# A change to a kernel

A Trainium2 kernel in raw Bass. Each change is traced through the code before it is run; then its result is given, and at the end why.

## The inputs

From the reference program:

~~~python
kernel_name = 'mk_xattn_ffn_d1_seqx_r2_16bc8c'
~~~

The reference program's inputs, by name, type and shape:

~~~text
x: float32 [4, 1024, 1024]
ctx_2048: float32 [4, 1024, 1024]
L0_ffn_pweight: float32 [1024, 1024, 4]
L0_ffn_nweight: float32 [1024, 1024, 4]
L0_ffn_exps: float32 [4]
L0_ffn_bexps: float32 [4]
L0_ffn_mask_weight: float32 [4]
L0_ffn_scale: float32 [1]
L0_ffn_pbias: float32 [1024, 4]
L0_ffn_nbias: float32 [1024, 4]
L0_ffn_biasscale: float32 [1]
~~~

## The kernel

This version passes the check below. Parts that the changes do not touch are left out, as marked.

~~~python
import math
from contextlib import ExitStack
import concourse.bass as bass
from concourse import mybir
ALU = mybir.AluOpType
ACT = mybir.ActivationFunctionType
AX_X = mybir.AxisListType.X
F32 = mybir.dt.float32
F16 = mybir.dt.float16
BF16 = mybir.dt.bfloat16
P = 128
B, SEQ, DM = 4, 1024, 1024
NT = SEQ // P
TILES = B * NT
H, D = 16, 64
KT_N = DM // P
NBITS = 4
EPS = 1e-5
SCALE = D ** -0.5
P_SCALE = 1024.0
MASKED = -1e30
ROUND = 1.5 * 2 ** 23
GROUP = 4
GROUPS = H // GROUP
HPJ = [4, 4, 2, 2, 1, 1, 1, 1]
HEAD_STRIDE = [128, 256, 512, 512, 1024, 1024, 1024, 1024]
V_PLACES, K_PLACES = 10, 9
WCH = 256
NWCH = DM // WCH
CHUNKS = 32
PAIRS = 4
class Job:
    def __init__(self, n, t, q, chunk0):
        self.n, self.t, self.q = n, t, q
        self.i = t % NT
        self.heads = HPJ[self.i]
        self.head0 = q * self.heads
        self.keys = (self.i + 1) * P
        self.par = n % 2
        blocks = self.heads * (self.i + 1)
        count = -(-blocks // 4)
        size = -(-blocks // count)
        self.chunks = [(chunk0 + c, range(size * c, min(size * c + size, blocks))) for c in range(count)]
        self.group = GROUPS * t + self.head0 // GROUP
        self.opens_group = self.head0 % GROUP == 0
        self.closes_group = (self.head0 + self.heads) % GROUP == 0
JOBS, FIRST = [], []
# ... lines 48 to 52 left out
LAST_OF_GROUP = [j.n for j in JOBS if j.closes_group]
def steps(t):
    return FIRST[t + 1] - FIRST[t]
def batch_end(t):
    return FIRST[(t // NT + 1) * NT]
def linear_plan(t):
    n = steps(t) if t < TILES else 0
    if t < 5:
        return []
    if t < 8:
        return [(t - 5, 0, n)]
    if t == 8:
        return [(3, 0, n // 2), (4, n // 2, n // 2)]
    return [(t - 4, 0, n)]
def y_plan(t):
    if t < 4 or t >= TILES:
        return []
    if t < 7:
        return [t - 4]
    if t == 7:
        return [3, 4]
    return [t - 3] + ([t - 2] if t == TILES - 1 else [])
TAIL = TILES - 4
MATMULS = 2 * 3 * KT_N
def matmuls_at(t, s):
    out = []
    for k, s0, n in linear_plan(t):
        if s0 <= s < s0 + n:
            out.append((k, MATMULS * (s - s0) // n, MATMULS * (s - s0 + 1) // n))
    return out
Y_HI, Y_LO = {4: 0, 8: 0, 16: 0}, {4: 1, 8: 2, 16: 2}
C_HI, C_LO = {4: 1, 8: 2, 16: 4}, {4: 2, 8: 4, 16: 6}
Q_STEPS = {4: (0, 1, 2, 3), 8: (1, 2, 4, 6), 16: (3, 5, 8, 11)}
BIAS = {4: 2, 8: 4, 16: 9}
Y_LATE = {0: (10, 12, 14), 4: (12, 13, 14), TILES - 3: (12, 13, 14)}
def q_at(t, s, part):
    if t + 2 >= TILES:
        return False
    late = {5: (6, 7, 9, 11), 6: (6, 7, 9, 11), 7: (6, 7, 9, 11), 8: (1, 2, 3, 3)}
    return s == late.get(t, Q_STEPS[steps(t)])[part]
def y_begun(t, s):
    late = [k for k in late_in(t) if Y_LATE[k][0] == s]
    return late + ([k for k in y_plan(t + 1) if k not in Y_LATE] if s == steps(t) - 1 else [])
def late_in(t):
    return [k for k in y_plan(t) if k in Y_LATE]
def y_at(t, s, part):
    return [k for k in y_plan(t)
            if s == (Y_LATE[k][part] if k in Y_LATE else (Y_HI, Y_LO)[part - 1][steps(t)])]
def weight_step(t, s):
    if t > 4 or (t == 4 and s >= CHUNKS + 2 - 24):
        return None
    return (0, 4, 8, 16, 24)[t] + s
def reached(eng, s, value):
    if value > 0:
        eng.wait_ge(s, value)
def build(nc, x, ctx_in, pweight, nweight, exps, bexps, mask_weight, scale, pbias, nbias, biasscale, out):
# ... lines 109 to 113 left out
    with ExitStack() as stack:
        def sb(name, shape, dt):
            return stack.enter_context(nc.sbuf_tensor(name, shape, dt))
        def sem(name):
            return stack.enter_context(nc.semaphore(name))
        wt = sb("wt", [P, 2, KT_N, DM], F16)
        v16 = sb("v16", [P, V_PLACES, H, 2 * D], F16)
        kt16 = sb("kt16", [P, K_PLACES, H, P], F16)
        ring = sb("ring", [P, NT, DM], F32)
        cin = sb("cin", [P, DM], F32)
        norm32 = sb("norm32", [P, DM], F32)
# ... lines 125 to 132 left out
        y16 = sb("y16", [P, 2, KT_N, P], F16)
        yt = sb("yt", [P, 2, 2 * KT_N, P], F16)
        bias_row = sb("bias_row", [P, DM], F32)
        id32 = sb("id32", [P, P], F32)
# ... lines 137 to 146 left out
        bvec = sb("bvec", [P, 8], F32)
        def as_f32(m, place):
            return m[:, place].rearrange("p h c -> p (h c)").bitcast(F32)
        pairs = [(as_f32(v16, 8), as_f32(v16, 9)), (as_f32(v16, 7), as_f32(kt16, 8)),
                 (as_f32(kt16, 7), as_f32(kt16, 6)), (as_f32(yt, 0), as_f32(yt, 1))]
        w32 = ring[:, 7, :]
        ones32 = y16[:, 0, 0:2, :].bitcast(F32).rearrange("p a b -> p (a b)")
        bits = y16[:, 1, 0, :].bitcast(F32).rearrange("p (a n) -> p a n", a=2)
        bdiag = norm32[:, :].rearrange("p (j q) -> p j q", j=8)
        coef = small[:, 14:18]
        slot = stack.enter_context(nc.psum_tensor("slot", [P, 2, 1024], F32))
        ptb = stack.enter_context(nc.psum_tensor("ptb", [P, 2, 512], F32))
        oacc = stack.enter_context(nc.psum_tensor("oacc", [P, GROUP, 2 * D], F32))
        ffnb = stack.enter_context(nc.psum_tensor("ffnb", [P, 512], F32))
# ... lines 161 to 164 left out
        k_in = [sem(f"k_in{r}") for r in range(2)]
        y_in = [sem(f"y_in{r}") for r in range(2)]
        w_in = [sem(f"w_in{r}") for r in range(PAIRS)]
        wt_in = sem("wt_in")
        out_done = [sem(f"out_done{r}") for r in range(4)]
        small_in = sem("small_in")
        s_done, mx_ready, p_done = sem("s_done"), sem("mx_ready"), sem("p_done")
# ... lines 172 to 175 left out
        y_stats, y_mv, y_rs, y_norm, y_hi, y_lo = (sem("y_" + n) for n in ("stats", "mv", "rs", "norm", "hi", "lo"))
        c_hi, c_lo = sem("c_hi"), sem("c_lo")
        bias_added, ffn_done, res_done = sem("bias_added"), sem("ffn_done"), sem("res_done")
        th_ready, d_ready, w_mul, w_sum, w_hi, w_lo = (
            sem("w_" + n) for n in ("tanh", "diff", "mul", "sum", "hi", "lo"))
        pool_const, coef_tanh, coef_step, bias_step = (
            sem(n) for n in ("pool_const", "coef_tanh", "coef_step", "bias_step"))
        bias_summed, bias_out = sem("bias_summed"), sem("bias_out")
        block = stack.enter_context(nc.Block())
        @block.sync
        def _(sp):
            def load_x(t):
                if t >= NT:
                    sp.wait_ge(out_done[(t - NT) % 4], 16 * ((t - NT) // 4 + 1))
                elif t == 7:
                    sp.wait_ge(w_lo, KT_N)
                sp.dma_start(ring[:, t % NT, :], x_t[t]).then_inc(x_in[t % 4], 16)
            def load_c(t):
                reached(sp, c_lo, t)
                sp.dma_start(cin[:, :], c_t[t]).then_inc(c_in, 16)
            def load_w(w):
                reached(sp, w_sum, w - PAIRS + 1)
                sp.dma_start(pairs[w % PAIRS][0], pw_t[w // NWCH, w % NWCH]).then_inc(w_in[w % PAIRS], 16)
                sp.dma_start(pairs[w % PAIRS][1], nw_t[w // NWCH, w % NWCH]).then_inc(w_in[w % PAIRS], 16)
            def turn_k(t):
                sp.wait_ge(c_lo, t + 1)
                if t >= K_PLACES:
                    sp.wait_ge(s_done, batch_end(t - K_PLACES))
                elif t >= 6:
                    sp.wait_ge(w_sum, CHUNKS)
                sp.dma_start_transpose(kt16[:, t % K_PLACES], v16[:, t % V_PLACES]).then_inc(k_in[t % 2], 16)
            def turn_q(t):
                sp.wait_ge(q_lo, t + 1)
                if t >= 2:
                    sp.wait_ge(s_done, FIRST[t - 1])
                sp.dma_start_transpose(qt[:, t % 2], q16[:, :, :]).then_inc(q_in[t % 2], 16)
            def swap_q(t):
                sp.wait_ge(q_in[t % 2], 16 * (t // 2 + 1))
                sp.dma_start(qs[0:D, t % 2], qt[D:P, t % 2]).then_inc(qs_in[t % 2], 16)
                sp.dma_start(qs[D:P, t % 2], qt[0:D, t % 2]).then_inc(qs_in[t % 2], 16)
            def turn_y(k):
                sp.wait_ge(y_lo, k + 1)
                if k < 2:
                    sp.wait_ge(w_sum, CHUNKS)
                else:
                    sp.wait_ge(ffn_done, 2 * (k - 2) + 2)
                sp.dma_start_transpose(yt[:, k % 2], y16[:, :, :, :].rearrange("p a k c -> p (a k) c")
                                       ).then_inc(y_in[k % 2], 16)
            def turn_w(o):
                sp.wait_ge(w_lo, o + 1)
                dst = wt[:, :, :, o * P:(o + 1) * P].rearrange("p a k c -> p (a k) c")
                sp.dma_start_transpose(dst, y16[:, :, :, :].rearrange("p a k c -> p (a k) c")).then_inc(wt_in, 16)
            def store(k):
                sp.wait_ge(res_done, 2 * k + 2)
                sp.dma_start(out_t[k], ring[:, k % NT, :]).then_inc(out_done[k % 4], 16)
            for at, src in ((0, exps), (4, bexps), (8, mask_weight), (12, scale), (13, biasscale)):
                n = src.shape[0]
                sp.dma_start(small[:, at:at + n], src.rearrange("(a n) -> a n", a=1).to_broadcast([P, n])
                             ).then_inc(small_in, 16)
            for k, src in enumerate((pbias, nbias)):
                sp.dma_start(bits[:, k, :], src.rearrange("(p j) n -> p (j n)", p=P)).then_inc(small_in, 16)
            load_x(0)
            load_c(0)
            load_x(1)
            load_w(0)
            load_x(2)
            load_w(1)
            turn_k(0)
            load_c(1)
            turn_q(0)
            swap_q(0)
            load_w(2)
            turn_k(1)
            load_c(2)
            turn_q(1)
            load_w(3)
            for t in range(TILES):
                n = steps(t)
                for s in range(n):
                    if s == 0:
                        if t >= 6:
                            for k, _, _ in linear_plan(t - 1)[-1:]:
                                store(k)
                        if t + 1 < TILES:
                            swap_q(t + 1)
                        if t == 8:
                            turn_y(4)
                    if s == (0 if 4 < t < 9 else n // 2):
                        ahead = {5: 7, 6: 8, 7: 9, 8: 10}.get(t, t + 3)
                        if t != 4 and ahead < TILES:
                            load_x(ahead)
                    if t == 8 and s == 3:
                        store(3)
                        load_x(11)
                    w = weight_step(t, s)
                    if w is not None:
                        if w >= 1 and w + 3 < CHUNKS:
                            load_w(w + 3)
                        if w >= 5 and w % NWCH == 1:
                            turn_w((w - 5) // NWCH)
                    if s == C_LO[n] and t + 3 < TILES:
                        load_c(t + 3)
                    for k in y_at(t, s, 2):
                        if k not in (4, TILES - 3):
                            turn_y(k)
                    if s == n - 1 and t + 2 < TILES:
                        turn_k(t + 2)
                        turn_q(t + 2)
            turn_y(TILES - 3)
# ... lines 285 to 288 left out
            for r in range(4):
                sp.wait_ge(out_done[r], 16 * TILES // 4)
        @block.tensor
        def _(pe):
            def scores(j):
                i, t = j.i, j.t
                if j.n == 0:
                    pe.wait_ge(bias_out, 2)
                reached(pe, p_done, j.n - 1)
                if j.q == 0:
                    pe.wait_ge(qs_in[t % 2], 32 * (t // 2 + 1))
                    pe.wait_ge(k_in[t % 2], 16 * (t // 2 + 1))
                place0 = t - i
                for hh in range(j.heads):
                    h, base = j.head0 + hh, hh * HEAD_STRIDE[i]
                    first = 0
                    while first <= i:
                        place = (place0 + first) % K_PLACES
                        end = min(i + 1, first // 4 * 4 + 4, first + K_PLACES - place)
                        dst = slot[:, j.par, base + first * P:base + end * P]
                        keys = kt16[:, place:place + end - first, h, :]
                        pe.matmul(dst, qt[:, t % 2, h, :], keys, start=True, stop=False, skip_group_check=True)
                        last = pe.matmul(dst, qs[:, t % 2, h, :], keys, start=False, stop=end <= i,
                                         skip_group_check=True)
                        first = end
                    last = pe.matmul(slot[:, j.par, base + i * P:base + (i + 1) * P], idb[:, :], maskb[:, :],
                                     start=False, stop=True, skip_group_check=True)
                last.then_inc(s_done, 1)
            def transpose_p(j):
                pe.wait_ge(p_done, j.n + 1)
                for c, blocks in j.chunks:
                    reached(pe, lo_done, c - 1)
                    for at, k in enumerate(blocks):
                        last = pe.transpose(ptb[:, c % 2, at * P:(at + 1) * P], p32[:, j.par, k * P:(k + 1) * P],
                                            id32[:, :])
                    last.then_inc(t_done, 1)
            def values(j):
                if j.opens_group:
                    reached(pe, osb_done, j.group)
                pe.wait_ge(lo_done, j.chunks[-1][0] + 1)
                for hh in range(j.heads):
                    h = j.head0 + hh
                    for blk in range(j.i + 1):
                        k = hh * (j.i + 1) + blk
                        cols = slice(k * P, (k + 1) * P)
                        v = v16[:, (j.t - j.i + blk) % V_PLACES, h]
                        pe.matmul(oacc[:, h % GROUP, :], pt_hi[:, j.par, cols], v,
                                  start=blk == 0, stop=False, skip_group_check=True)
                        last = pe.matmul(oacc[:, h % GROUP, 0:D], pt_lo[:, j.par, cols], v[:, 0:D],
                                         start=False, stop=blk == j.i, skip_group_check=True)
                last.then_inc(pv_done, 1)
            def linear(k, m0, m1, spare=None):
                for m in range(m0, m1):
                    half, r = divmod(m, 3 * KT_N)
                    term, kk = divmod(r, KT_N)
                    a, c = ((0, 0), (1, 0), (0, 1))[term]
                    if m == 0:
                        pe.wait_ge(y_in[k % 2], 16 * (k // 2 + 1))
                        if k == 0:
                            pe.wait_ge(wt_in, 16 * KT_N)
                    dst = ffnb[:, :] if spare is None or half == 0 else spare
                    if r == 0 and (spare is None or k > TAIL or half == 0):
                        reached(pe, res_done, 2 * k + half - (k > TAIL))
                    last = pe.matmul(dst, yt[:, k % 2, a * KT_N + kk, :], wt[:, c, kk, half * 512:half * 512 + 512],
                                     start=r == 0, stop=r == 3 * KT_N - 1)
                    if r == 3 * KT_N - 1:
                        last.then_inc(ffn_done, 1)
            pe.wait_ge(pool_const, 9)
            pe.wait_ge(bias_step, 18)
            for j in range(8):
                last = pe.matmul(slot[:, 0, j * P:(j + 1) * P], ones32[:, :], bdiag[:, j, :], start=True, stop=True)
            last.then_inc(bias_summed, 1)
            scores(JOBS[0])
            scores(JOBS[1])
            for j in JOBS:
                if j.n + 2 < len(JOBS):
                    scores(JOBS[j.n + 2])
                if j.n > 1:
                    values(JOBS[j.n - 2])
                transpose_p(j)
                for k, m0, m1 in matmuls_at(j.t, j.q):
                    linear(k, m0, m1)
            values(JOBS[-2])
            values(JOBS[-1])
            pe.wait_ge(p_done, len(JOBS))
            for k in range(TAIL, TILES):
                linear(k, 0, MATMULS, slot[:, 0, 0:512])
        @block.scalar
        def _(act):
            def exponentials(j):
                act.wait_ge(mx_ready, j.n + 1)
                for hh in range(j.heads):
                    base = hh * HEAD_STRIDE[j.i]
                    last = nc.scalar.activation(
                        p32[:, j.par, hh * j.keys:(hh + 1) * j.keys], slot[:, j.par, base:base + j.keys],
                        ACT.Exp, bias=mx[:, j.par, hh:hh + 1], scale=1.0,
                        accum_out=rowsum[:, j.t % 2, j.head0 + hh:j.head0 + hh + 1])
                last.then_inc(p_done, 1)
            def high_parts(j):
                reached(act, pv_done, j.n - 1)
                for c, blocks in j.chunks:
                    act.wait_ge(t_done, c + 1)
                    nc.scalar.activation(pt_hi[:, j.par, P * blocks.start:P * blocks.stop],
                                         ptb[:, c % 2, 0:P * len(blocks)], ACT.Copy, scale=P_SCALE
                                         ).then_inc(hi_done, 1)
            def output(g):
                act.wait_ge(pv_done, LAST_OF_GROUP[g] + 1)
                reached(act, osb_added, g - 1)
                nc.scalar.activation(osb[:, g % 2], oacc[:, :, :], ACT.Copy, scale=1.0 / P_SCALE
                                     ).then_inc(osb_done, 1)
            def q_split(t):
                act.wait_ge(q_norm, t + 1)
                if t > 0:
                    act.wait_ge(q_in[(t - 1) % 2], 16 * ((t - 1) // 2 + 1))
                nc.scalar.copy(q16[:, :, 0:D], norm32[:, :].rearrange("p (h d) -> p h d", d=D)).then_inc(q_hi, 1)
            def c_split(t):
                act.wait_ge(c_in, 16 * (t + 1))
                if t >= V_PLACES:
                    act.wait_ge(pv_done, batch_end(t - V_PLACES))
                elif t >= 7:
                    act.wait_ge(w_sum, CHUNKS)
                nc.scalar.copy(v16[:, t % V_PLACES, :, 0:D], cin[:, :].rearrange("p (h d) -> p h d", d=D)
                               ).then_inc(c_hi, 1)
            def y_split(k):
                act.wait_ge(y_norm, k + 1)
                if k == 0:
                    act.wait_ge(wt_in, 16 * KT_N)
                else:
                    act.wait_ge(y_in[(k - 1) % 2], 16 * ((k - 1) // 2 + 1))
                nc.scalar.copy(y16[:, 0, :, :], norm32[:, :].rearrange("p (k c) -> p k c", c=P)).then_inc(y_hi, 1)
            def weights_high(o):
                act.wait_ge(w_sum, NWCH * (o + 1))
                reached(act, wt_in, 16 * o)
                nc.scalar.copy(y16[:, 0, :, :], w32.rearrange("p (k c) -> p k c", c=P)).then_inc(w_hi, 1)
            def chunk_tanh(w):
                act.wait_ge(w_in[w % PAIRS], 32 * (w // PAIRS + 1))
                for half in pairs[w % PAIRS]:
                    last = nc.scalar.activation(half, half, ACT.Tanh, scale=0.5)
                last.then_inc(th_ready, 1)
            def weights(w):
                if w >= 5 and w % NWCH == 1:
                    weights_high((w - 5) // NWCH)
                if w < CHUNKS:
                    chunk_tanh(w)
            act.wait_ge(small_in, 16 * 7)
            nc.scalar.activation(coef, small[:, 8:12], ACT.Tanh, scale=0.5).then_inc(coef_tanh, 1)
            act.wait_ge(bias_summed, 1)
            nc.scalar.copy(bias_row[:, :].rearrange("p (q j) -> p j q", j=8)[:, 0:4, :],
                           slot[:, 0, 0:512].rearrange("p (j q) -> p j q", j=4)).then_inc(bias_out, 1)
            c_split(0)
            q_split(0)
            c_split(1)
            q_split(1)
            exponentials(JOBS[0])
            exponentials(JOBS[1])
            for j in JOBS:
                t, s = j.t, j.q
                if j.n > 1 and JOBS[j.n - 2].closes_group:
                    output(JOBS[j.n - 2].group)
                high_parts(j)
                if j.n + 2 < len(JOBS):
                    exponentials(JOBS[j.n + 2])
                w = weight_step(t, s)
                if w is not None:
                    weights(w)
                for k in y_at(t, s, 1):
                    y_split(k)
                if s == C_HI[steps(t)] and t + 2 < TILES:
# ... lines 457 to 463 left out
        def _(dve):
            def maxima(j):
                dve.wait_ge(s_done, j.n + 1)
                src = slot[:, j.par, :].rearrange("p (h c) -> p h c", c=HEAD_STRIDE[j.i])
                nc.vector.tensor_reduce(mx[:, j.par, 0:j.heads], src[:, 0:j.heads, 0:j.keys], AX_X, ALU.max,
                                        negate=True).then_inc(mx_ready, 1)
            def low_parts(j):
                for c, blocks in j.chunks:
                    dve.wait_ge(hi_done, c + 1)
                    cols = slice(P * blocks.start, P * blocks.stop)
                    nc.vector.scalar_tensor_tensor(pt_lo[:, j.par, cols], ptb[:, c % 2, 0:P * len(blocks)], P_SCALE,
                                                   pt_hi[:, j.par, cols], ALU.mult, ALU.subtract
                                                   ).then_inc(lo_done, 1)
            def reciprocals(g):
                dve.wait_ge(p_done, LAST_OF_GROUP[g] + 1)
                reached(dve, att_ready, g - 1)
                h0 = GROUP * (g % GROUPS)
                nc.vector.reciprocal(rinv[:, g % 2, :], rowsum[:, g // GROUPS % 2, h0:h0 + GROUP]
                                     ).then_inc(rinv_ready, 1)
# ... lines 483 to 489 left out
            def q_moments(t):
                dve.wait_ge(x_in[t % 4], 16 * (t // 4 + 1))
                moments(0, t, ring[:, t % NT, :], q_stats, q_mv, q_rs)
            def y_moments(k):
                dve.wait_ge(x1_ready, GROUPS * (k + 1))
                moments(1, k, ring[:, k % NT, :], y_stats, y_mv, y_rs)
            def q_split(t):
                dve.wait_ge(q_hi, t + 1)
                nc.vector.tensor_tensor(q16[:, :, D:2 * D], norm32[:, :].rearrange("p (h d) -> p h d", d=D),
                                        q16[:, :, 0:D], ALU.subtract).then_inc(q_lo, 1)
            def c_split(t):
                dve.wait_ge(c_hi, t + 1)
                v = v16[:, t % V_PLACES]
                nc.vector.tensor_tensor(v[:, :, D:2 * D], cin[:, :].rearrange("p (h d) -> p h d", d=D),
                                        v[:, :, 0:D], ALU.subtract).then_inc(c_lo, 1)
            def y_split(k):
                dve.wait_ge(y_hi, k + 1)
                nc.vector.tensor_tensor(y16[:, 1, :, :], norm32[:, :].rearrange("p (k c) -> p k c", c=P),
                                        y16[:, 0, :, :], ALU.subtract).then_inc(y_lo, 1)
            def result(k, half, spare=None):
                if half == 0:
                    dve.wait_ge(bias_added, k + 1)
                dve.wait_ge(ffn_done, 2 * k + half + 1)
                cols = ring[:, k % NT, 512 * half:512 * half + 512]
                src = ffnb[:, :] if spare is None or half == 0 else spare
                nc.vector.tensor_tensor(cols, src, cols, ALU.add).then_inc(res_done, 1)
            def weights_sum(w):
                a = pairs[w % PAIRS][0].rearrange("p (k n) -> p k n", n=NBITS)
                dve.wait_ge(d_ready, w + 1)
                nc.vector.tensor_tensor(a, a, coef.unsqueeze(1).to_broadcast([P, WCH, NBITS]), ALU.mult
                                        ).then_inc(w_mul, 1)
                reached(dve, w_lo, w // NWCH)
                dve.wait_ge(w_mul, w + 1)
                nc.vector.tensor_reduce(w32[:, w % NWCH * WCH:(w % NWCH + 1) * WCH], a, AX_X, ALU.add
                                        ).then_inc(w_sum, 1)
            def weights_low(o):
                dve.wait_ge(w_hi, o + 1)
                nc.vector.tensor_tensor(y16[:, 1, :, :], w32.rearrange("p (k c) -> p k c", c=P), y16[:, 0, :, :],
                                        ALU.subtract).then_inc(w_lo, 1)
            def weights(w):
                if w >= 5 and w % NWCH == 1:
                    weights_low((w - 5) // NWCH)
                if 1 <= w <= CHUNKS:
                    weights_sum(w - 1)
            links = [0]
            def bias_link(ins):
                links[0] += 1
                ins.then_inc(bias_step, 1)
                dve.wait_ge(bias_step, links[0])
            dve.wait_ge(coef_tanh, 1)
            bias_link(nc.vector.tensor_scalar(coef, coef, 0.5, 0.5, ALU.mult, ALU.add))
            bias_link(nc.vector.tensor_tensor(coef, coef, small[:, 0:4], ALU.mult))
            bias_link(nc.vector.tensor_scalar(coef, coef, small[:, 12:13], 0.5, ALU.mult, ALU.mult))
            bias_link(nc.vector.tensor_tensor(bits[:, 0, :], bits[:, 0, :], bits[:, 1, :], ALU.subtract))
            bit = bits[:, 0, :].rearrange("p (j n) -> p j n", n=NBITS)
            bias_link(nc.vector.tensor_scalar(bvec[:, :], bit[:, :, 0], small[:, 4:5], None, ALU.mult))
            for n in range(1, NBITS):
# ... lines 547 to 551 left out
            bias_link(nc.vector.tensor_scalar(bvec[:, :], bvec[:, :], ROUND, 1.0 / levels, ALU.subtract, ALU.mult))
            bias_link(nc.vector.tensor_scalar(bvec[:, :], bvec[:, :], small[:, 13:14], None, ALU.mult))
            assert links[0] == 12
            dve.wait_ge(pool_const, 9)
            for j in range(8):
                ins = nc.vector.tensor_scalar(bdiag[:, j, :], id32[:, :], bvec[:, j:j + 1], None, ALU.mult)
                if j >= 2:
                    ins.then_inc(bias_step, 1)
            dve.wait_ge(bias_summed, 1)
            nc.vector.tensor_copy(bias_row[:, :].rearrange("p (q j) -> p j q", j=8)[:, 4:8, :],
                                  slot[:, 0, 512:1024].rearrange("p (j q) -> p j q", j=4)).then_inc(bias_out, 1)
            q_moments(0)
            c_split(0)
            q_split(0)
            q_moments(1)
            c_split(1)
            q_split(1)
            maxima(JOBS[0])
            maxima(JOBS[1])
            for j in JOBS:
                t, s = j.t, j.q
                if j.n + 2 < len(JOBS):
                    maxima(JOBS[j.n + 2])
                if j.n > 1 and JOBS[j.n - 2].closes_group:
                    reciprocals(JOBS[j.n - 2].group)
                low_parts(j)
                w = weight_step(t, s)
                if w is not None:
                    weights(w)
                for k in y_at(t, s, 2):
                    y_split(k)
                if s == C_LO[steps(t)] and t + 2 < TILES:
# ... lines 584 to 603 left out
        def _(pool):
# ... lines 605 to 617 left out
            def q_prepare(t, y_before):
                deviation(0, t, q_mv, q_rs, 1.0 / SCALE ** 2)
                reached(pool, q_lo, t)
                reached(pool, y_lo, y_before)
                normalise(0, ring[:, t % NT, :], q_norm)
# ... lines 623 to 631 left out
            def add_attention(g):
                pool.wait_ge(osb_done, g + 1)
                reached(pool, x1_ready, g)
                o = osb[:, g % 2]
                nc.gpsimd.tensor_tensor(att[:, :, :], o[:, :, 0:D], o[:, :, D:2 * D], ALU.add).then_inc(osb_added, 1)
                pool.wait_ge(osb_added, g + 1)
                pool.wait_ge(rinv_ready, g + 1)
                nc.gpsimd.tensor_tensor(att[:, :, :], att[:, :, :],
                                        rinv[:, g % 2, :].unsqueeze(2).to_broadcast([P, GROUP, D]),
                                        ALU.mult).then_inc(att_ready, 1)
                pool.wait_ge(att_ready, g + 1)
                c0 = GROUP * D * (g % GROUPS)
                dst = ring[:, g // GROUPS % NT, c0:c0 + GROUP * D]
                nc.gpsimd.tensor_tensor(dst, dst, att[:, :, :].rearrange("p h d -> p (h d)"), ALU.add
                                        ).then_inc(x1_ready, 1)
            def difference(w):
                pool.wait_ge(th_ready, w + 1)
                a, c = pairs[w % PAIRS]
                nc.gpsimd.tensor_tensor(a, a, c, ALU.subtract).then_inc(d_ready, 1)
            nc.gpsimd.memset(id32[:, :], 0.0).then_inc(pool_const, 1)
            nc.gpsimd.memset(idb[:, :], 0.0).then_inc(pool_const, 1)
            nc.gpsimd.memset(maskb[:, :], 0.0).then_inc(pool_const, 1)
            nc.gpsimd.memset(ones32[:, :], 1.0).then_inc(pool_const, 1)
            nc.gpsimd.memset(half_neg[:, :], -0.5).then_inc(pool_const, 1)
            pool.wait_ge(pool_const, 5)
            for m in (id32, idb):
                nc.gpsimd.affine_select(out=m[:, :], in_=m[:, :], compare_op=ALU.not_equal, fill=1.0, base=0,
                                        pattern=[[-1, P]], channel_multiplier=1).then_inc(pool_const, 1)
            nc.gpsimd.affine_select(out=maskb[:, :], in_=maskb[:, :], compare_op=ALU.is_ge, fill=MASKED, base=0,
                                    pattern=[[-1, P]], channel_multiplier=1).then_inc(pool_const, 1)
            nc.gpsimd.memset(rowsum[:, :, :], 1.0).then_inc(pool_const, 1)
            pool.wait_ge(bias_summed, 1)
            q_prepare(0, 0)
            q_prepare(1, 0)
            made, q_made = 0, 2
            for j in JOBS:
                t, s = j.t, j.q
                w = weight_step(t, s)
                if w is not None and w < CHUNKS:
                    difference(w)
                if j.n > 1 and JOBS[j.n - 2].closes_group:
                    add_attention(JOBS[j.n - 2].group)
                if q_at(t, s, 1):
                    q_prepare(t + 2, made)
                    q_made += 1
                for k in y_plan(t):
# ... lines 678 to 689 left out
_INS = ['x', 'ctx_2048', 'L0_ffn_pweight', 'L0_ffn_nweight', 'L0_ffn_exps', 'L0_ffn_bexps', 'L0_ffn_mask_weight',
        'L0_ffn_scale', 'L0_ffn_pbias', 'L0_ffn_nbias', 'L0_ffn_biasscale']
def kernel(**inputs):
# ... lines 693 to 697 left out
    for name in _INS:
        a = _np.ascontiguousarray(inputs[name])
        arrays[f"in_{name}_dram"] = a
        args.append(nc.dram_tensor(f"in_{name}_dram", a.shape, mybir.dt.from_np(a.dtype), kind="ExternalInput").ap())
    args.append(nc.dram_tensor("out_0_dram", (B, SEQ, DM), F32, kind="ExternalOutput").ap())
# ... lines 703 to 706 left out
~~~

## The check

Each version is built for the chip and then run in the instruction-level simulator with its race detector on. The run must end, and the outputs must be finite and agree with the reference within bounds. A version can fail by a data race, a semaphore race, a deadlock, NaN or inf, wrong values, a read of memory that it has not written, or a refusal by the build. The simulator fills memory that was never written with NaN and refuses most reads of bytes that still belong to an earlier tile.

## Change 1, to the kernel above

~~~diff
--- before.py
+++ after.py
@@ -28,7 +28,8 @@
 WCH = 256
 NWCH = DM // WCH
 CHUNKS = 32
-PAIRS = 4
+UNITS = CHUNKS // 2
+PAIRS = 6
 class Job:
     def __init__(self, n, t, q, chunk0):
         self.n, self.t, self.q = n, t, q
@@ -56,21 +57,10 @@
 def batch_end(t):
     return FIRST[(t // NT + 1) * NT]
 def linear_plan(t):
-    n = steps(t) if t < TILES else 0
-    if t < 5:
+    return [(t - 4, 0, steps(t))] if 4 <= t < TILES else []
+def y_plan(t):
+    if t < 3 or t >= TILES:
         return []
-    if t < 8:
-        return [(t - 5, 0, n)]
-    if t == 8:
-        return [(3, 0, n // 2), (4, n // 2, n // 2)]
-    return [(t - 4, 0, n)]
-def y_plan(t):
-    if t < 4 or t >= TILES:
-        return []
-    if t < 7:
-        return [t - 4]
-    if t == 7:
-        return [3, 4]
     return [t - 3] + ([t - 2] if t == TILES - 1 else [])
 TAIL = TILES - 4
 MATMULS = 2 * 3 * KT_N
@@ -84,12 +74,9 @@
 C_HI, C_LO = {4: 1, 8: 2, 16: 4}, {4: 2, 8: 4, 16: 6}
 Q_STEPS = {4: (0, 1, 2, 3), 8: (1, 2, 4, 6), 16: (3, 5, 8, 11)}
 BIAS = {4: 2, 8: 4, 16: 9}
-Y_LATE = {0: (10, 12, 14), 4: (12, 13, 14), TILES - 3: (12, 13, 14)}
+Y_LATE = {TILES - 3: (12, 13, 14)}
 def q_at(t, s, part):
-    if t + 2 >= TILES:
-        return False
-    late = {5: (6, 7, 9, 11), 6: (6, 7, 9, 11), 7: (6, 7, 9, 11), 8: (1, 2, 3, 3)}
-    return s == late.get(t, Q_STEPS[steps(t)])[part]
+    return t + 2 < TILES and s == Q_STEPS[steps(t)][part]
 def y_begun(t, s):
     late = [k for k in late_in(t) if Y_LATE[k][0] == s]
     return late + ([k for k in y_plan(t + 1) if k not in Y_LATE] if s == steps(t) - 1 else [])
@@ -98,10 +85,6 @@
 def y_at(t, s, part):
     return [k for k in y_plan(t)
             if s == (Y_LATE[k][part] if k in Y_LATE else (Y_HI, Y_LO)[part - 1][steps(t)])]
-def weight_step(t, s):
-    if t > 4 or (t == 4 and s >= CHUNKS + 2 - 24):
-        return None
-    return (0, 4, 8, 16, 24)[t] + s
 def reached(eng, s, value):
     if value > 0:
         eng.wait_ge(s, value)
@@ -147,12 +130,13 @@
         bvec = sb("bvec", [P, 8], F32)
         def as_f32(m, place):
             return m[:, place].rearrange("p h c -> p (h c)").bitcast(F32)
-        pairs = [(as_f32(v16, 8), as_f32(v16, 9)), (as_f32(v16, 7), as_f32(kt16, 8)),
-                 (as_f32(kt16, 7), as_f32(kt16, 6)), (as_f32(yt, 0), as_f32(yt, 1))]
-        w32 = ring[:, 7, :]
+        pairs = [(as_f32(v16, 9), as_f32(v16, 8)), (as_f32(v16, 7), as_f32(kt16, 8)),
+                 (as_f32(kt16, 7), as_f32(kt16, 6)), (as_f32(v16, 6), as_f32(kt16, 5)),
+                 (ring[:, 7, :], ring[:, 6, :]), (as_f32(v16, 5), as_f32(yt, 0))]
+        coef_diag = as_f32(yt, 1)[:, 0:NBITS * P].rearrange("p (n q) -> p n q", n=NBITS)
         ones32 = y16[:, 0, 0:2, :].bitcast(F32).rearrange("p a b -> p (a b)")
         bits = y16[:, 1, 0, :].bitcast(F32).rearrange("p (a n) -> p a n", a=2)
-        bdiag = norm32[:, :].rearrange("p (j q) -> p j q", j=8)
+        bdiag = bias_row[:, :].rearrange("p (j q) -> p j q", j=8)
         coef = small[:, 14:18]
         slot = stack.enter_context(nc.psum_tensor("slot", [P, 2, 1024], F32))
         ptb = stack.enter_context(nc.psum_tensor("ptb", [P, 2, 512], F32))
@@ -165,7 +149,6 @@
         k_in = [sem(f"k_in{r}") for r in range(2)]
         y_in = [sem(f"y_in{r}") for r in range(2)]
         w_in = [sem(f"w_in{r}") for r in range(PAIRS)]
-        wt_in = sem("wt_in")
         out_done = [sem(f"out_done{r}") for r in range(4)]
         small_in = sem("small_in")
         s_done, mx_ready, p_done = sem("s_done"), sem("mx_ready"), sem("p_done")
@@ -176,8 +159,7 @@
         y_stats, y_mv, y_rs, y_norm, y_hi, y_lo = (sem("y_" + n) for n in ("stats", "mv", "rs", "norm", "hi", "lo"))
         c_hi, c_lo = sem("c_hi"), sem("c_lo")
         bias_added, ffn_done, res_done = sem("bias_added"), sem("ffn_done"), sem("res_done")
-        th_ready, d_ready, w_mul, w_sum, w_hi, w_lo = (
-            sem("w_" + n) for n in ("tanh", "diff", "mul", "sum", "hi", "lo"))
+        th_ready, d_ready, w_turned, w_hi, w_lo = (sem("w_" + n) for n in ("tanh", "diff", "turned", "hi", "lo"))
         pool_const, coef_tanh, coef_step, bias_step = (
             sem(n) for n in ("pool_const", "coef_tanh", "coef_step", "bias_step"))
         bias_summed, bias_out = sem("bias_summed"), sem("bias_out")
@@ -187,22 +169,22 @@
             def load_x(t):
                 if t >= NT:
                     sp.wait_ge(out_done[(t - NT) % 4], 16 * ((t - NT) // 4 + 1))
-                elif t == 7:
-                    sp.wait_ge(w_lo, KT_N)
+                elif t >= 6:
+                    sp.wait_ge(w_turned, UNITS)
                 sp.dma_start(ring[:, t % NT, :], x_t[t]).then_inc(x_in[t % 4], 16)
             def load_c(t):
                 reached(sp, c_lo, t)
                 sp.dma_start(cin[:, :], c_t[t]).then_inc(c_in, 16)
             def load_w(w):
-                reached(sp, w_sum, w - PAIRS + 1)
+                reached(sp, w_turned, (w - PAIRS) // 2 + 1)
                 sp.dma_start(pairs[w % PAIRS][0], pw_t[w // NWCH, w % NWCH]).then_inc(w_in[w % PAIRS], 16)
                 sp.dma_start(pairs[w % PAIRS][1], nw_t[w // NWCH, w % NWCH]).then_inc(w_in[w % PAIRS], 16)
             def turn_k(t):
                 sp.wait_ge(c_lo, t + 1)
                 if t >= K_PLACES:
                     sp.wait_ge(s_done, batch_end(t - K_PLACES))
-                elif t >= 6:
-                    sp.wait_ge(w_sum, CHUNKS)
+                elif t >= 5:
+                    sp.wait_ge(w_turned, UNITS)
                 sp.dma_start_transpose(kt16[:, t % K_PLACES], v16[:, t % V_PLACES]).then_inc(k_in[t % 2], 16)
             def turn_q(t):
                 sp.wait_ge(q_lo, t + 1)
@@ -216,68 +198,56 @@
             def turn_y(k):
                 sp.wait_ge(y_lo, k + 1)
                 if k < 2:
-                    sp.wait_ge(w_sum, CHUNKS)
+                    sp.wait_ge(w_turned, UNITS)
                 else:
                     sp.wait_ge(ffn_done, 2 * (k - 2) + 2)
                 sp.dma_start_transpose(yt[:, k % 2], y16[:, :, :, :].rearrange("p a k c -> p (a k) c")
                                        ).then_inc(y_in[k % 2], 16)
-            def turn_w(o):
-                sp.wait_ge(w_lo, o + 1)
-                dst = wt[:, :, :, o * P:(o + 1) * P].rearrange("p a k c -> p (a k) c")
-                sp.dma_start_transpose(dst, y16[:, :, :, :].rearrange("p a k c -> p (a k) c")).then_inc(wt_in, 16)
             def store(k):
                 sp.wait_ge(res_done, 2 * k + 2)
                 sp.dma_start(out_t[k], ring[:, k % NT, :]).then_inc(out_done[k % 4], 16)
+            load_x(0)
+            load_c(0)
             for at, src in ((0, exps), (4, bexps), (8, mask_weight), (12, scale), (13, biasscale)):
                 n = src.shape[0]
                 sp.dma_start(small[:, at:at + n], src.rearrange("(a n) -> a n", a=1).to_broadcast([P, n])
                              ).then_inc(small_in, 16)
             for k, src in enumerate((pbias, nbias)):
                 sp.dma_start(bits[:, k, :], src.rearrange("(p j) n -> p (j n)", p=P)).then_inc(small_in, 16)
-            load_x(0)
-            load_c(0)
+            load_w(0)
             load_x(1)
-            load_w(0)
-            load_x(2)
-            load_w(1)
             turn_k(0)
             load_c(1)
+            load_w(1)
             turn_q(0)
             swap_q(0)
-            load_w(2)
             turn_k(1)
             load_c(2)
             turn_q(1)
+            load_w(2)
             load_w(3)
+            load_x(2)
+            load_w(4)
+            load_w(5)
             for t in range(TILES):
                 n = steps(t)
                 for s in range(n):
                     if s == 0:
-                        if t >= 6:
-                            for k, _, _ in linear_plan(t - 1)[-1:]:
-                                store(k)
+                        if t >= 5:
+                            store(t - 5)
                         if t + 1 < TILES:
                             swap_q(t + 1)
-                        if t == 8:
-                            turn_y(4)
-                    if s == (0 if 4 < t < 9 else n // 2):
-                        ahead = {5: 7, 6: 8, 7: 9, 8: 10}.get(t, t + 3)
-                        if t != 4 and ahead < TILES:
-                            load_x(ahead)
-                    if t == 8 and s == 3:
-                        store(3)
-                        load_x(11)
-                    w = weight_step(t, s)
-                    if w is not None:
-                        if w >= 1 and w + 3 < CHUNKS:
-                            load_w(w + 3)
-                        if w >= 5 and w % NWCH == 1:
-                            turn_w((w - 5) // NWCH)
+                    if s == n // 2 and t + 3 < TILES:
+                        load_x(t + 3)
                     if s == C_LO[n] and t + 3 < TILES:
                         load_c(t + 3)
                     for k in y_at(t, s, 2):
-                        if k not in (4, TILES - 3):
+                        if k != TILES - 3:
                             turn_y(k)
+                    u = FIRST[t] + s + 3
+                    if u < UNITS:
+                        load_w(2 * u)
+                        load_w(2 * u + 1)
                     if s == n - 1 and t + 2 < TILES:
                         turn_k(t + 2)
                         turn_q(t + 2)
@@ -292,8 +262,6 @@
         def _(pe):
             def scores(j):
                 i, t = j.i, j.t
-                if j.n == 0:
-                    pe.wait_ge(bias_out, 2)
                 reached(pe, p_done, j.n - 1)
                 if j.q == 0:
                     pe.wait_ge(qs_in[t % 2], 32 * (t // 2 + 1))
@@ -323,6 +291,8 @@
                                             id32[:, :])
                     last.then_inc(t_done, 1)
             def values(j):
+                if j.n == 0:
+                    pe.wait_ge(bias_out, 2)
                 if j.opens_group:
                     reached(pe, osb_done, j.group)
                 pe.wait_ge(lo_done, j.chunks[-1][0] + 1)
@@ -345,7 +315,7 @@
                     if m == 0:
                         pe.wait_ge(y_in[k % 2], 16 * (k // 2 + 1))
                         if k == 0:
-                            pe.wait_ge(wt_in, 16 * KT_N)
+                            pe.wait_ge(w_lo, UNITS)
                     dst = ffnb[:, :] if spare is None or half == 0 else spare
                     if r == 0 and (spare is None or k > TAIL or half == 0):
                         reached(pe, res_done, 2 * k + half - (k > TAIL))
@@ -353,19 +323,31 @@
                                      start=r == 0, stop=r == 3 * KT_N - 1)
                     if r == 3 * KT_N - 1:
                         last.then_inc(ffn_done, 1)
+            def weights(u):
+                reached(pe, w_lo, u)
+                pe.wait_ge(d_ready, 2 * u + 2)
+                for b in range(4):
+                    a = pairs[(2 * u + b // 2) % PAIRS][0].rearrange("p (k n) -> p k n", n=NBITS)
+                    for n in range(NBITS):
+                        last = pe.matmul(ffnb[:, b * P:(b + 1) * P], a[:, b % 2 * P:(b % 2 + 1) * P, n],
+                                         coef_diag[:, n, :], start=n == 0, stop=n == NBITS - 1)
+                last.then_inc(w_turned, 1)
             pe.wait_ge(pool_const, 9)
+            scores(JOBS[0])
+            scores(JOBS[1])
             pe.wait_ge(bias_step, 18)
             for j in range(8):
-                last = pe.matmul(slot[:, 0, j * P:(j + 1) * P], ones32[:, :], bdiag[:, j, :], start=True, stop=True)
+                bank = oacc[:, j, :] if j < 4 else ffnb[:, (j - 4) * P:(j - 3) * P]
+                last = pe.matmul(bank, ones32[:, :], bdiag[:, j, :], start=True, stop=True)
             last.then_inc(bias_summed, 1)
-            scores(JOBS[0])
-            scores(JOBS[1])
             for j in JOBS:
                 if j.n + 2 < len(JOBS):
                     scores(JOBS[j.n + 2])
                 if j.n > 1:
                     values(JOBS[j.n - 2])
                 transpose_p(j)
+                if j.n < UNITS:
+                    weights(j.n)
                 for k, m0, m1 in matmuls_at(j.t, j.q):
                     linear(k, m0, m1)
             values(JOBS[-2])
@@ -405,52 +387,50 @@
                 act.wait_ge(c_in, 16 * (t + 1))
                 if t >= V_PLACES:
                     act.wait_ge(pv_done, batch_end(t - V_PLACES))
-                elif t >= 7:
-                    act.wait_ge(w_sum, CHUNKS)
+                elif t >= 5:
+                    act.wait_ge(w_turned, UNITS)
                 nc.scalar.copy(v16[:, t % V_PLACES, :, 0:D], cin[:, :].rearrange("p (h d) -> p h d", d=D)
                                ).then_inc(c_hi, 1)
             def y_split(k):
                 act.wait_ge(y_norm, k + 1)
-                if k == 0:
-                    act.wait_ge(wt_in, 16 * KT_N)
-                else:
+                if k > 0:
                     act.wait_ge(y_in[(k - 1) % 2], 16 * ((k - 1) // 2 + 1))
                 nc.scalar.copy(y16[:, 0, :, :], norm32[:, :].rearrange("p (k c) -> p k c", c=P)).then_inc(y_hi, 1)
-            def weights_high(o):
-                act.wait_ge(w_sum, NWCH * (o + 1))
-                reached(act, wt_in, 16 * o)
-                nc.scalar.copy(y16[:, 0, :, :], w32.rearrange("p (k c) -> p k c", c=P)).then_inc(w_hi, 1)
+            def weights_high(u):
+                act.wait_ge(w_turned, u + 1)
+                nc.scalar.copy(wt[:, 0, u % 2 * 4:u % 2 * 4 + 4, u // 2 * P:(u // 2 + 1) * P],
+                               ffnb.rearrange("p (k c) -> p k c", c=P)).then_inc(w_hi, 1)
             def chunk_tanh(w):
                 act.wait_ge(w_in[w % PAIRS], 32 * (w // PAIRS + 1))
                 for half in pairs[w % PAIRS]:
                     last = nc.scalar.activation(half, half, ACT.Tanh, scale=0.5)
                 last.then_inc(th_ready, 1)
-            def weights(w):
-                if w >= 5 and w % NWCH == 1:
-                    weights_high((w - 5) // NWCH)
-                if w < CHUNKS:
-                    chunk_tanh(w)
+            c_split(0)
             act.wait_ge(small_in, 16 * 7)
             nc.scalar.activation(coef, small[:, 8:12], ACT.Tanh, scale=0.5).then_inc(coef_tanh, 1)
+            q_split(0)
+            chunk_tanh(0)
+            c_split(1)
+            q_split(1)
+            chunk_tanh(1)
+            exponentials(JOBS[0])
+            exponentials(JOBS[1])
             act.wait_ge(bias_summed, 1)
             nc.scalar.copy(bias_row[:, :].rearrange("p (q j) -> p j q", j=8)[:, 0:4, :],
-                           slot[:, 0, 0:512].rearrange("p (j q) -> p j q", j=4)).then_inc(bias_out, 1)
-            c_split(0)
-            q_split(0)
-            c_split(1)
-            q_split(1)
-            exponentials(JOBS[0])
-            exponentials(JOBS[1])
+                           oacc[:, :, :]).then_inc(bias_out, 1)
             for j in JOBS:
                 t, s = j.t, j.q
                 if j.n > 1 and JOBS[j.n - 2].closes_group:
                     output(JOBS[j.n - 2].group)
+                if 0 <= j.n - 1 < UNITS:
+                    weights_high(j.n - 1)
                 high_parts(j)
+                if j.n + 1 < UNITS:
+                    chunk_tanh(2 * j.n + 2)
                 if j.n + 2 < len(JOBS):
                     exponentials(JOBS[j.n + 2])
-                w = weight_step(t, s)
-                if w is not None:
-                    weights(w)
+                if j.n + 1 < UNITS:
+                    chunk_tanh(2 * j.n + 3)
                 for k in y_at(t, s, 1):
                     y_split(k)
                 if s == C_HI[steps(t)] and t + 2 < TILES:
@@ -513,33 +493,30 @@
                 cols = ring[:, k % NT, 512 * half:512 * half + 512]
                 src = ffnb[:, :] if spare is None or half == 0 else spare
                 nc.vector.tensor_tensor(cols, src, cols, ALU.add).then_inc(res_done, 1)
-            def weights_sum(w):
-                a = pairs[w % PAIRS][0].rearrange("p (k n) -> p k n", n=NBITS)
-                dve.wait_ge(d_ready, w + 1)
-                nc.vector.tensor_tensor(a, a, coef.unsqueeze(1).to_broadcast([P, WCH, NBITS]), ALU.mult
-                                        ).then_inc(w_mul, 1)
-                reached(dve, w_lo, w // NWCH)
-                dve.wait_ge(w_mul, w + 1)
-                nc.vector.tensor_reduce(w32[:, w % NWCH * WCH:(w % NWCH + 1) * WCH], a, AX_X, ALU.add
-                                        ).then_inc(w_sum, 1)
-            def weights_low(o):
-                dve.wait_ge(w_hi, o + 1)
-                nc.vector.tensor_tensor(y16[:, 1, :, :], w32.rearrange("p (k c) -> p k c", c=P), y16[:, 0, :, :],
-                                        ALU.subtract).then_inc(w_lo, 1)
-            def weights(w):
-                if w >= 5 and w % NWCH == 1:
-                    weights_low((w - 5) // NWCH)
-                if 1 <= w <= CHUNKS:
-                    weights_sum(w - 1)
+            def weights_low(u):
+                dve.wait_ge(w_hi, u + 1)
+                rows, cols = slice(u % 2 * 4, u % 2 * 4 + 4), slice(u // 2 * P, (u // 2 + 1) * P)
+                nc.vector.tensor_tensor(wt[:, 1, rows, cols], ffnb.rearrange("p (k c) -> p k c", c=P),
+                                        wt[:, 0, rows, cols], ALU.subtract).then_inc(w_lo, 1)
             links = [0]
             def bias_link(ins):
                 links[0] += 1
                 ins.then_inc(bias_step, 1)
                 dve.wait_ge(bias_step, links[0])
+            q_moments(0)
+            c_split(0)
             dve.wait_ge(coef_tanh, 1)
             bias_link(nc.vector.tensor_scalar(coef, coef, 0.5, 0.5, ALU.mult, ALU.add))
             bias_link(nc.vector.tensor_tensor(coef, coef, small[:, 0:4], ALU.mult))
             bias_link(nc.vector.tensor_scalar(coef, coef, small[:, 12:13], 0.5, ALU.mult, ALU.mult))
+            dve.wait_ge(pool_const, 9)
+            for n in range(NBITS):
+                nc.vector.tensor_scalar(coef_diag[:, n, :], id32[:, :], coef[:, n:n + 1], None, ALU.mult
+                                        ).then_inc(coef_step, 1)
+            q_split(0)
+            q_moments(1)
+            c_split(1)
+            q_split(1)
             bias_link(nc.vector.tensor_tensor(bits[:, 0, :], bits[:, 0, :], bits[:, 1, :], ALU.subtract))
             bit = bits[:, 0, :].rearrange("p (j n) -> p j n", n=NBITS)
             bias_link(nc.vector.tensor_scalar(bvec[:, :], bit[:, :, 0], small[:, 4:5], None, ALU.mult))
@@ -552,32 +529,24 @@
             bias_link(nc.vector.tensor_scalar(bvec[:, :], bvec[:, :], ROUND, 1.0 / levels, ALU.subtract, ALU.mult))
             bias_link(nc.vector.tensor_scalar(bvec[:, :], bvec[:, :], small[:, 13:14], None, ALU.mult))
             assert links[0] == 12
-            dve.wait_ge(pool_const, 9)
             for j in range(8):
                 ins = nc.vector.tensor_scalar(bdiag[:, j, :], id32[:, :], bvec[:, j:j + 1], None, ALU.mult)
                 if j >= 2:
                     ins.then_inc(bias_step, 1)
+            maxima(JOBS[0])
+            maxima(JOBS[1])
             dve.wait_ge(bias_summed, 1)
             nc.vector.tensor_copy(bias_row[:, :].rearrange("p (q j) -> p j q", j=8)[:, 4:8, :],
-                                  slot[:, 0, 512:1024].rearrange("p (j q) -> p j q", j=4)).then_inc(bias_out, 1)
-            q_moments(0)
-            c_split(0)
-            q_split(0)
-            q_moments(1)
-            c_split(1)
-            q_split(1)
-            maxima(JOBS[0])
-            maxima(JOBS[1])
+                                  ffnb.rearrange("p (j q) -> p j q", j=4)).then_inc(bias_out, 1)
             for j in JOBS:
                 t, s = j.t, j.q
                 if j.n + 2 < len(JOBS):
                     maxima(JOBS[j.n + 2])
                 if j.n > 1 and JOBS[j.n - 2].closes_group:
                     reciprocals(JOBS[j.n - 2].group)
+                if 0 <= j.n - 1 < UNITS:
+                    weights_low(j.n - 1)
                 low_parts(j)
-                w = weight_step(t, s)
-                if w is not None:
-                    weights(w)
                 for k in y_at(t, s, 2):
                     y_split(k)
                 if s == C_LO[steps(t)] and t + 2 < TILES:
@@ -660,17 +629,19 @@
             nc.gpsimd.affine_select(out=maskb[:, :], in_=maskb[:, :], compare_op=ALU.is_ge, fill=MASKED, base=0,
                                     pattern=[[-1, P]], channel_multiplier=1).then_inc(pool_const, 1)
             nc.gpsimd.memset(rowsum[:, :, :], 1.0).then_inc(pool_const, 1)
-            pool.wait_ge(bias_summed, 1)
             q_prepare(0, 0)
+            difference(0)
             q_prepare(1, 0)
+            difference(1)
             made, q_made = 0, 2
             for j in JOBS:
                 t, s = j.t, j.q
-                w = weight_step(t, s)
-                if w is not None and w < CHUNKS:
-                    difference(w)
+                if j.n + 1 < UNITS:
+                    difference(2 * j.n + 2)
                 if j.n > 1 and JOBS[j.n - 2].closes_group:
                     add_attention(JOBS[j.n - 2].group)
+                if j.n + 1 < UNITS:
+                    difference(2 * j.n + 3)
                 if q_at(t, s, 1):
                     q_prepare(t + 2, made)
                     q_made += 1
~~~

### Trace

**Step 1: the hunks in order.**
- Constants: `PAIRS` becomes 6 and `UNITS = 16`.
- Plans: `linear_plan`, `y_plan`, `Y_LATE` and `q_at` become regular, and `weight_step` goes.
- Buffers: `pairs` gets six entries over v16 places 5 to 9, kt16 places 5 to 8, ring 6 and 7, and yt 0. `coef_diag` lies in yt 1. `bdiag` moves from norm32 to bias_row.
- Semaphores: `wt_in`, `w_mul`, `w_sum` go and `w_turned` comes.
- Sync queue: new load order and new gates, and `turn_w` is gone.
- TensorE: the wait on `bias_out` moves into `values`. Bias sums go to oacc and ffnb. `weights(u)` is added, writing ffnb.
- ScalarE and VectorE: weights are split from ffnb into `wt`. The bias copies read oacc and ffnb. The preamble is reordered.
- GpSimd: two differences per job, and the wait on `bias_summed` is gone.

**Step 2: sizes of the staging buffers.** One place of v16 holds 16·128 fp16 = 4096 bytes = 1024 fp32, which is 256 inputs × 4 bits. ring 6 and 7 hold 1024 fp32 each. yt 0 holds 16·128 fp16 = 4096 bytes. `coef_diag` needs 4·128 fp32 = 2048 bytes of yt 1. Everything fits, and no allocation grows.

**Step 3: does another user reach the staged bytes too early?**
- `turn_k(5)` and up wait `w_turned >= 16`, and so does `c_split(5)`.
- `load_x(6)` and `load_x(7)` wait for the same value, and `turn_y(0)` and `turn_y(1)` do too.
- v16 5 to 9, kt16 5 to 8, ring 6 and 7, and both yt places are therefore covered.
- A reload, `load_w(6)`, waits `(6-6)//2+1 = 1`, so unit 0 (chunks 0 and 1) has been read.
- A middle trip, `load_w(16)`, waits 6: units 0 to 5 are done, which covers chunk 10 in slot 4.
- The last, `load_w(31)`, waits 13, which covers chunk 25 in slot 1.
- The second half of a pair is read only by `difference`, whose `d_ready` TensorE awaits before `w_turned`. This closes.

**Step 4: who writes `coef_diag` before TensorE reads it?** VectorE writes four slices with `coef_step`, on which no printed line waits. TensorE instead waits `bias_step >= 18`. The count is 12 links plus 6 diagonals (j = 2 to 7). The diagonals follow `coef_diag` on the VectorE queue, which the Trainium skill (PSUM page) calls strict FIFO. The completion increment at 18 comes from a later instruction, and `bdiag` 0 and 1 rest on the same order. The `coef` reads follow link 3, which is waited. No separate fault is shown here.

**Step 5: `bdiag` in bias_row.** VectorE writes it and TensorE reads it after 18. Both bias copies overwrite bias_row after `bias_summed >= 1`, which the eighth matmul increments. This closes on `act.wait_ge(bias_summed, 1)` and its VectorE twin. With `bdiag` out of norm32, GpSimd's removed wait on `bias_summed` has nothing there left to protect. `ones32` is in y16 0, which ScalarE rewrites in `y_split(0)` only after its own `bias_summed` wait.

**Step 6: the preamble for a cycle.**
- Sync: `load_w(0)`, `load_x(1)`, `turn_k(0)` (needs `c_lo` 1), `load_c(1)`, `load_w(1)`, `turn_q(0)` (needs `q_lo` 1).
- VectorE reaches `q_split(0)` after `coef_tanh`, which ScalarE raises after `c_split(0)` and the seven small loads, all issued first.
- ScalarE `chunk_tanh(0)` has its loads, and `q_split(1)` needs `turn_q(0)`, already passed.
- GpSimd `difference(0)` needs `th_ready` 1, before `q_prepare(1)`.
- TensorE `scores(0)` and `scores(1)` need no bias result.
- VectorE then raises `bias_step` to 18 before `maxima(0)`. No cycle.

**Step 7: the job loop for a cycle.** At job 0 TensorE's `weights(0)` needs `d_ready` 2, from the preamble. At job 1, `weights(1)` needs `w_lo` 1 and `d_ready` 4. ScalarE raises `w_hi` 1 at job 1 before `high_parts(1)`, and VectorE raises `w_lo` 1 before `low_parts(1)`. Tanh 2 and 3 come at job 0. Unit 15 needs chunks 30 and 31, loaded by Sync at job 12 after `w_turned` 13. That unit is turned at job 12. No cycle.

**Step 8: values of the weights.** `weights(u)` computes `a.T @ (coef·I)` for four bit planes. Within bank ffnb, block b finishes n = 0 to 3 before block b+1 starts. The clear by the next `start` therefore touches only finished sums; the skill's PSUM page says it clears bits, not data. For u = 3, b = 2: chunk 7, o = 1, input tile 6; `weights_high` writes rows 4 to 7 at columns 128 to 255, and row 4+2 = 6 agrees.

**Step 9: who reads ffnb before `weights(0)` overwrites it?**
- The bias sums for j = 4 to 7 lie in ffnb, and VectorE reads them:
 `nc.vector.tensor_copy(... ffnb.rearrange(...)).then_inc(bias_out, 1)`.
- The only TensorE wait for that copy is `pe.wait_ge(bias_out, 2)`, in `values` for `j.n == 0`.
- The loop calls `values(JOBS[j.n - 2])` only when `j.n > 1`, so that wait is met at job 2. `weights(0)` is issued at job 0.

Is another path ordering it? After the bias matmuls and before `weights(0)`, TensorE waits for:
- `scores(JOBS[2])`: `p_done >= 1`.
- `transpose_p(JOBS[0])`: `p_done >= 1`. The job has 4 blocks in one chunk, so `reached(lo_done, -1)` emits nothing.
- `weights(0)`: `reached(pe, w_lo, 0)` emits nothing, then `d_ready >= 2`.

`p_done` 1 comes from exponentials of job 0, which need `mx_ready` 1, raised by `maxima(0)`. VectorE issues its copy after `maxima(1)`, later than that. `d_ready` 2 rests on tanh 0 and 1 and GpSimd's preamble, also earlier than the copy. Nothing TensorE has observed follows the copy.

The first matmul of `weights(0)` writes `ffnb[:, 0:128]`, part of the copy's source, with no order between them. The same bank and quadrants are shared, so it is also the collision the PSUM page describes. `weights(1)` waits `w_lo` 1, which VectorE raises after the copy, so only unit 0 is exposed.

**Step 10: the oacc half.** ScalarE reads oacc for the bias. `values(JOBS[0])`, the first later writer, waits `bias_out` 2. This closes.

**Step 11: remaining places.** `linear(0)` waits `w_lo >= 16` before its ffnb writes and `wt` reads; `w_lo` follows `w_hi` through VectorE's wait. `y_split(0)` loses `wt_in` because y16 no longer stages weights. `y_prepare` and `add_bias` are left out and are not judged. `ffnb.rearrange` on a handle is unusual beside `ffnb[:, :]`, but the printed lines show no refusal.

**Step 12: forecast.** One fault stands: `weights(0)` overwrites ffnb with no wait on VectorE's bias copy. The missing order exists on every schedule, though the actual overlap depends on timing. A detector of unordered accesses should report it before any bias value is compared. The forecast is a data race on the ffnb bank.

Verdict before the run: it fails with a data race (chance of passing: 6 in 100).

### Result

The version failed with a data race.

~~~text
PsumBankConflict: PSUM bank conflict (core 0): DVE READ(ffnb) and the earlier PE WRITE(ffnb) both use PSUM bank 7, partitions 0-31, and nothing orders them: the earlier instruction is PE instruction #51 and engine DVE is only synchronized with PE instructions through #32.
Prior Instruction I-774 :  PE Matmult out=[dt.float32@ffnb_set:[[512, 128], [1, 128]]] in=[dt.float32@yt_set+1280:[[2048, 128], [1, 128]], dt.float32@v16_set+9218:[[10240, 128], [4, 128]]] start_tensor_calc=False stop_tensor_calc=False tile_size=(128, 128) tile_position=(0, 0) 
Current Instruction I-17565 : DVE TensorCopy wait:S[bias_summed]>=1 out=[dt.float32@bias_row_set+4:[[1024, 128], [1, 4], [8, 128]]] in=[dt.float32@ffnb_set:[[512, 128], [1, 512]]]  update:S[bias_out]++1
~~~

## Trying a fix

Step 9 found this fault. DVE is synchronized through PE #32, the eighth bias matmul after 24 score matmuls; PE #51, after 12 more and four transposes, is `weights(0)` at b = 0, n = 2. A wait on `bias_out` must precede that unit.

~~~diff
--- before.py
+++ after.py
@@ -325,4 +325,6 @@
                         last.then_inc(ffn_done, 1)
             def weights(u):
+                if u == 0:
+                    pe.wait_ge(bias_out, 2)
                 reached(pe, w_lo, u)
                 pe.wait_ge(d_ready, 2 * u + 2)
~~~

At 2, `bias_out` counts both bias copies, so the VectorE read of `ffnb` precedes every write of `weights(0)`. No cycle arises: the copies need only `bias_summed` and the maxima and exponentials of jobs 0 and 1, all fed by earlier TensorE work. The wait in `values` becomes redundant but harmless. The remaining risk is a second race hidden by this one, chiefly where left-out `y_prepare` or `add_bias` meets the new plans. Chance of passing: 77 in 100.

The patched version passed the check.

The pass confirms that the wait in `weights(0)` orders the reported pair and that no hidden second fault shows in the check; the patched version was not run on a chip. The patch cures the fault and keeps the change. It gives up overlap of unit 0 with both bias copies, though only VectorE's reads `ffnb`. The wait could also stand just before TensorE's job loop. The try's "need only" leaves out the rest of the preamble queued before the copies, such as `q_split(1)` on both engines and ScalarE's `chunk_tanh(1)`, which other engines feed as well; none of it waits for `weights(0)`, so there is still no cycle.

## Why change 1 failed

The deciding rule is on the Trainium skill's PSUM page: accesses by two engines to one bank and quadrant must be ordered. In the original kernel the bias sums lay in `slot`, and `scores` waited `bias_out >= 2` before its first write there; TensorE had no `weights` yet. By that page, overlap on a chip risks a collision error and bad data; early overwriting alone would also spoil the bias.

The trace in hindsight. The forecast was right, and by the reported cause; step 9 decided it.

Step 3 is false in "read only by `difference`": `chunk_tanh` also reads and rewrites both halves in place, though `th_ready` puts it before `difference`. Its "`turn_k(5)` and up wait `w_turned >= 16`" holds only for t = 5 to 8; from t = 9 the wait is on `s_done`.

Step 7 is false in "That unit is turned at job 12": unit 15 is turned at job 15; unit 12, which raises `w_turned` to 13, is turned at job 12.

Step 9's "also earlier than the copy" claims an order that the code does not make for `chunk_tanh(1)` and `difference(1)`: neither they nor VectorE's copy wait for the other. Its conclusion stands, because `d_ready` 2 does not rest on the copy.

The patched version's pass also answers step 11's doubt about `ffnb.rearrange`. It adds no wait on `coef_step`, so for the check the order that step 4 found through `bias_step` is enough.

To carry over. When a PSUM result that another engine reads shares a bank and quadrant with other matmuls, find the first matmul that writes there after those the reader waits for, and check that it is ordered after the reader's completion. A wait that stands only before a later writer, of this bank or another, does not order it.
